# A change to a kernel

A Trainium2 kernel in raw Bass. Each change is traced through the code before it is run; then its result is given, and at the end why.

## The inputs

The reference program's inputs, by name, type and shape:

~~~text
x: float32 [32, 128, 256]
ctx_1024: float32 [32, 128, 256]
mask_BxS2_ik0: int32 [32, 128]
g_xattn: float32 [2]
g_ffn: float32 [2]
L0_ffn_W: float32 [256, 256]
L0_ffn_Wp: float32 [64, 256]
L0_ffn_bp: float32 [64]
L0_ffn_sim: float32 [64, 4]
L0_ffn_temp: float32 [1]
L0_ffn_Wd0: float32 [1, 256]
L0_ffn_Wu0: float32 [256, 1]
L0_ffn_Wd1: float32 [2, 256]
L0_ffn_Wu1: float32 [256, 2]
L0_ffn_Wd2: float32 [4, 256]
L0_ffn_Wu2: float32 [256, 4]
L0_ffn_Wd3: float32 [8, 256]
L0_ffn_Wu3: float32 [256, 8]
L1_xattn_Wq: float32 [256, 256]
L1_xattn_Wk: float32 [256, 256]
L1_xattn_Wv: float32 [256, 256]
L1_xattn_Wo: float32 [256, 256]
L1_ffn_router_w: float32 [256, 8]
L1_ffn_w_in: float32 [8, 256, 256]
L1_ffn_b_in: float32 [8, 256]
L1_ffn_w_out: float32 [8, 256, 256]
L1_ffn_b_out: float32 [8, 256]
~~~

## The kernel

This version passes the check below. Parts that the changes do not touch are left out, as marked.

~~~python
import itertools
import math
from contextlib import ExitStack
import concourse.bass as bass
from concourse import mybir
F32 = mybir.dt.float32
F16 = mybir.dt.float16
U32 = mybir.dt.uint32
I32 = mybir.dt.int32
ALU = mybir.AluOpType
ACT = mybir.ActivationFunctionType
AX = mybir.AxisListType.X
BATCH, S, D = 32, 128, 256
KT = D // 128
NP = BATCH // 2
HEADS, HD = 16, 16
PROJ = 64
RANKS = (1, 2, 4, 8)
NA = len(RANKS)
# ... lines 20 to 26 stand in the diff
SUB = BLK // 128
CAP = TOKENS + BLK
TILES = (TOP * TOKENS + NE * (BLK - 1)) // BLK
BLOCKS = SUB * TILES
SPARES = TILES - TOP * TOKENS // BLK
LEFT = BLOCKS * 128
XB, YB, CHUNK = 5, 5, 8
MORE, WIDER, GROUP = 9, 20, 3
WIDE = D + 1
LN_EPS = 1e-5
CLAMP_MAX = 4.605170185988092
C_BASE, C_K, C_V, C_Q, C_SMALL = 0, 256, 512, 768, 1024
C_ROUTER = C_SMALL + SMALL
WCOLS = C_ROUTER + NE
K_CAP, K_ID = 0, NE
K_TRI = K_ID + NE
K_THR = K_TRI + NE * NE
K_BLK = K_THR + NE * (TOKENS // 128)
EARLY, EARLY_PAIRS = 16, 12
STAGES = (8, EARLY_PAIRS, 14, NP)
PLANNED = EARLY + -(-(TILES - EARLY) // CHUNK) * CHUNK
KCOLS = K_BLK + PLANNED
def need(eng, sem, count):
    if count > 0:
        eng.wait_ge(sem, count)
def build(nc, x, ctx, mask, gates_in, temp, bp, sim, wall, wp, wu, wo, w_in, b_in, w_out, b_out, decay, eye, before,
          routing, y_rows_in, left_rows_in, out):
    st = ExitStack()
    with st:
        def sb(name, shape, dt=F32):
            return st.enter_context(nc.sbuf_tensor(name, shape, dt))
        def bank(name, dt=F32):
            return st.enter_context(nc.psum_tensor(name, [128, 512], dt))
        def sem(name):
            return st.enter_context(nc.semaphore(name))
        ident = sb("ident", [128, 128])
        ident16 = sb("ident16", [128, 128], F16)
        decay_t = sb("decay_t", [128, 128])
        w_hi = sb("w_hi", [128, KT, WCOLS], F16)
        w_lo = sb("w_lo", [128, KT, WCOLS], F16)
        wo_t = sb("wo_t", [128, KT, D])
        wu_f32 = sb("wu_f32", [128, D])
        wu_parts = sb("wu_parts", [128, D], F16)
        small_bias = sb("small_bias", [128, SMALL])
        gates_raw = sb("gates_raw", [128, 4])
        tanh_g = sb("tanh_g", [128, 4])
        mask_i = sb("mask_i", [128, BATCH], I32)
        keep_all = sb("keep_all", [128, BATCH])
        minus_half = sb("minus_half", [128, 8])
        adapter_id = sb("adapter_id", [128, 2, RSUM])
        adapter_wt = sb("adapter_wt", [128, 2, NA])
        wp_t = sb("wp_t", [PROJ, D])
        sim_t = sb("sim_t", [PROJ, NA])
        sim_sq = sb("sim_sq", [PROJ, NA])
        sim_inv = sb("sim_inv", [PROJ, NA])
        sim_n = sb("sim_n", [PROJ, NA])
        temp_t = sb("temp_t", [PROJ, 1])
        temp_e = sb("temp_e", [PROJ, 1])
        bp_col = sb("bp_col", [PROJ, 1])
        bp_wide = sb("bp_wide", [PROJ, 128])
        ones = sb("ones", [PROJ, 128])
        xs = sb("xs", [128, BATCH, D])
        route = sb("route", [128, KCOLS])
        before_t = sb("before_t", [128, 128], F16)
        ones16 = sb("ones16", [128, 128], F16)
        gate_all = sb("gate_all", [128, BATCH, TOP])
        rdiff = sb("rdiff", [128, BATCH, NE])
        picks = sb("picks", [128, BATCH * TOP, NE])
        y_rows = sb("y_rows", [128, NP, 2 * TOP])
        left_rows = sb("left_rows", [128, BLOCKS])
        zeros = sb("zeros", [128, WIDE])
        seen = sb("seen", [128, len(STAGES), NE])
        cuts = sb("cuts", [128, len(STAGES) + 1, NE])
        added = sb("added", [128, len(STAGES), NE])
        ahead = sb("ahead", [128, len(STAGES)])
        end = sb("end", [128, len(STAGES), NE])
        starts = sb("starts", [128, len(STAGES) * NE + 1])
        skip = sb("skip", [128, len(STAGES) * NE])
        capped = sb("capped", [128, 2 * NE + 1])
        used = sb("used", [128, 2, NE])
        caps = sb("caps", [128, NE])
        last_end = sb("last_end", [128, NE + 1])
        last_on = sb("last_on", [128, NE])
        early_room = sb("early_room", [128, 2 * NE * (2 * 128 * EARLY_PAIRS // BLK + NE) + EARLY * 3 * NE])
        row_sum = sb("row_sum", [128, PLANNED - EARLY])
        row_at = sb("row_at", [128, PLANNED - EARLY])
        last_sum = sb("last_sum", [128, PLANNED - EARLY])
        place = sb("place", [128, SUB])
        again = sb("again", [128, PLANNED - EARLY])
        is_again = sb("is_again", [128, TILES - EARLY, SUB])
        owner = sb("owner", [128, PLANNED - EARLY])
        table = sb("table", [1, len(LINES), PLANNED], I32)
        bout_t = sb("bout_t", [128, NE, D])
        def two(name, shape, dt=F32):
            return [sb(f"{name}{i}", shape, dt) for i in range(2)]
        pause_t = sb("pause_t", [128, 2])
        half_ones = sb("half_ones", [128, 2])
        win_hi = sb("win_hi", [128, NE, KT, D], F16)
        win_lo = sb("win_lo", [128, NE, KT, D], F16)
        wout_hi = sb("wout_hi", [128, NE, KT, D], F16)
        wout_lo = sb("wout_lo", [128, NE, KT, D], F16)
        w_stage = two("w_stage", [128, KT, D])
        bin_t = sb("bin_t", [128, NE, KT])
        outer, front, pairs = sb, ExitStack(), ExitStack()
        def sb(name, shape, dt=F32):
            return pairs.enter_context(nc.sbuf_tensor(name, shape, dt))
        def two(name, shape, dt=F32):
            return [sb(f"{name}{i}", shape, dt) for i in range(2)]
        def right(name, shape, dt=F32):
            return front.enter_context(nc.sbuf_tensor(name, shape, dt, side="right"))
        def right_two(name, shape, dt=F32):
            return [right(f"{name}{i}", shape, dt) for i in range(2)]
        LN = "ABCE"
        xn_e = [outer(f"xn_E{i}", [128, 2 * TOP, WIDE]) for i in range(2)]
        slot_u = [outer(f"slot_u{i}", [128, 2 * TOP], U32) for i in range(2)]
        xt_hi = {"E": sb("xt_hi_E", [128, KT, 256], F16)}
        xt_lo = {"E": sb("xt_lo_E", [128, KT, 256], F16)}
        stats = {"E": sb("stats_E", [128, 2, 6])}
        mv = {"E": two("mv_E", [128, 2, 2])}
        var = {"E": two("var_E", [128, 2])}
        rstd = {"E": two("rstd_E", [128, 2])}
        shift = {"E": two("shift_E", [128, 2])}
        parts = two("parts", [128, len(KINDS), KT, 256], F16)
        k_stack = two("k_stack", [128, 4, KT, 256], F16)
# ... lines 151 to 157 stand in the diff
        rindex = sb("rindex", [128, 2, 8], U32)
# ... lines 159 to 165 stand in the diff
        x1 = right_two("x1", [128, 2, D])
        moved = right("moved", [128, 2, D])
        ln_gain = right_two("ln_gain", [128, 2])
        for k in "ABC":
            stats[k] = right(f"stats_{k}", [128, 2, 6])
            mv[k] = right_two(f"mv_{k}", [128, 2, 2])
            var[k] = right_two(f"var_{k}", [128, 2])
            rstd[k] = right_two(f"rstd_{k}", [128, 2])
        xn = {k: right(f"xn_{k}", [128, 2, D]) for k in "BC"}
        for k in "BC":
            xt_hi[k] = right(f"xt_hi_{k}", [128, KT, 256], F16)
            xt_lo[k] = right(f"xt_lo_{k}", [128, KT, 256], F16)
        ct_hi = right("ct_hi", [128, KT, 256], F16)
        ct_lo = right("ct_lo", [128, KT, 256], F16)
        small = right("small", [128, 2, SMALL])
        square = right("square", [128, 2, PROJ])
        norm2 = right("norm2", [128, 2])
        norm2c = right("norm2c", [128, 2])
        inv_norm = right("inv_norm", [128, 2])
        lg = right("lg", [128, 2, NA])
        lmax = right("lmax", [128, 2])
        ldiff = right("ldiff", [128, 2, NA])
        lsig = right("lsig", [128, 2, NA])
        lsig_n = right("lsig_n", [128, 2, NA])
        lrec = right("lrec", [128, 2, NA])
        lexp = right("lexp", [128, 2, NA])
        lsum = right("lsum", [128, 2])
        ltop = right("ltop", [128, 2])
        lcode = right("lcode", [128, 2, NA])
        lwin = right("lwin", [128, 2])
        picked = right("picked", [128, 2, RSUM])
        down = right("down", [128, 2, RSUM])
# ... lines 198 to 206 stand in the diff
        h_f32 = several("h_f32", 2, [128, KT, BLK])
# ... lines 208 to 214 stand in the diff
        rrec = outer("rrec", [128, BATCH, NE])
        rexp = outer("rexp", [128, BATCH, NE])
        rsum = outer("rsum", [128, BATCH])
        rinv = outer("rinv", [128, BATCH])
        pick_exp = outer("pick_exp", [128, BATCH, TOP, NE])
        top_exp = outer("top_exp", [128, BATCH, TOP])
        y_got = [outer(f"y_got{i}", [128, 2, TOP * D]) for i in range(PICK_BUFS)]
        result = [outer(f"result{i}", [128, 2, D]) for i in range(PICK_BUFS)]
        xb = xb_ring + [outer(f"late_xb{i}", [128, SUB, WIDE]) for i in range(MORE)]
        names = ["R", "T", "J", "F", "G", "S0", "S1", "O"]
        P = {n: bank(f"ps_{n}") for n in names}
        bank_r = P["R"][:, :].rearrange("p (b d) -> p b d", b=2)
        bank_t = P["T"][:, :].rearrange("p (k b s) -> p k b s", k=KT, b=2)
        bank_j = P["J"][:, :].rearrange("p (k c) -> p k c", k=2)
        bank_f = P["F"][:, :].rearrange("p (b d) -> p b d", b=2)
        bank_g = P["G"]
        g_small = bank_g[:, 0:2 * SMALL].rearrange("p (b c) -> p b c", b=2)
        g_down = bank_g[:, G_DOWN:G_DOWN + 128].bitcast(F16).rearrange("p (b s) -> p b s", b=2)
        g_logits = bank_g[:, G_LOGITS:G_LOGITS + 2 * NE].rearrange("p (b e) -> p b e", b=2)
        g_rank = bank_g[:, G_RANK:G_RANK + 3 * NE].rearrange("p (b e) -> p b e", b=3)
        bank_s = [P[f"S{i}"][:, :].rearrange("p (n h s) -> p n h s", n=2, h=2) for i in range(2)]
        bank_av = P["O"][:, :].rearrange("p (k b s) -> p k b s", k=KT, b=2)
        bank_o = P["O"][:, :].rearrange("p (b d) -> p b d", b=2)
        tail_sums = [P[n][:, :].rearrange("p (b d) -> p b d", b=2) for n in ("O", "T", "R", "S1")]
        late_rows = bank_g[:, 0:SUB * (TILES - EARLY)]
        xb_banks = [P[n][:, :].rearrange("p (k s) -> p k s", k=KT) for n in ("R", "T")]
        hid_banks = [P[n][:, :].rearrange("p (k s) -> p k s", k=KT) for n in ("F", "S0")]
        y_banks = [P[n][:, :].rearrange("p (b d) -> p b d", b=SUB) for n in ("J", "S1")]
        s_gates = sem("gates_and_temperature_loaded")
        s_sim = sem("similarities_loaded")
        s_decay = sem("decay_loaded")
        s_ident = sem("identity_loaded")
        s_small_bias = sem("projection_bias_loaded")
        s_const = sem("constants_loaded")
        s_wkv = sem("key_value_weights_loaded")
        s_wrest = sem("small_query_weights_loaded")
        s_wbase = sem("base_weights_loaded")
        s_wo = sem("output_weights_loaded")
        s_wup = sem("adapter_ups_loaded")
        s_zero = sem("zeroed")
        s_iota = sem("iotas_made")
        s_set = sem("setup_vector_steps")
        s_set_p = sem("setup_pool_steps_and_pauses")
        s_set_t = sem("setup_products")
        s_set_a = sem("setup_scalar_steps")
        s_whi = sem("weights_hi_made")
        s_wlo = sem("weights_lo_made")
        s_x = [sem(f"x_and_then_late_blocks_loaded{i}") for i in range(2)]
        s_c = [sem("ctx_and_then_late_blocks_loaded"), sem("ctx_loaded1")]
        s_late = s_x + s_c[:1]
        s_stats = {k: sem(f"stats_{k}_made") for k in LN}
        s_aggr = {k: sem(f"mean_{k}_made") for k in LN}
        s_var = {k: sem(f"variance_{k}_made") for k in LN}
        s_rstd = {k: sem(f"rstd_{k}_made") for k in LN}
        s_shift = {"E": sem("shift_E_made")}
        s_xn = {k: sem(f"normed_{k}") for k in "BCE"}
        s_kv = sem("ctx_squared")
        s_scan = sem("running_sum_made")
        s_gain = sem("gain_A_made")
        s_moved = sem("sum_weighted")
        s_x1 = sem("x1_made")
        s_t = {k: sem(f"transposed_{k}") for k in "BCET"}
        s_hi = {k: sem(f"transposed_{k}_hi_copied") for k in "BCET"}
        s_lo = {k: sem(f"transposed_{k}_lo_copied") for k in "BCET"}
        s_small = sem("small_product_made")
        s_base = sem("base_product_made")
        s_small_got = sem("small_products_copied")
        s_square = sem("projection_squared")
        s_norm = sem("norm_clamped")
        s_inv = sem("inverse_norm_made")
        s_b = sem("adapter_gate_steps")
        s_lsig = sem("adapter_sigmoids_made")
        s_down = sem("gated_downs_split")
        s_down_t = sem("gated_downs_transposed")
        s_down_got = sem("transposed_downs_copied")
        s_up = sem("ups_added")
        s_x2 = sem("x2_made")
        s_part = {k: sem(f"{k}_product_made") for k in "kqv"}
        s_part_hi = {k: sem(f"{k}_hi_copied") for k in "kq"}
        s_part_lo = {k: sem(f"{k}_lo_copied") for k in "kq"}
# ... lines 295 to 299 left out
        s_pv = sem("values_weighted")
# ... lines 301 to 331 left out
        s_y_row = sem("output_rows_taken")
        s_y_out = sem("expert_output_made")
        s_y_kept = [sem(f"expert_output_scattered{i}") for i in range(YB)]
# ... lines 335 to 346 left out
        block = st.enter_context(nc.Block())
        def side(i):
# ... lines 349 to 351 left out
        def loaded(eng, i):
            if home(i) < XB:
                eng.wait_ge(s_xb[home(i)], 16 * sum(home(j) == home(i) for j in range(i + 1)))
            else:
                eng.wait_ge(s_late[(home(i) - XB) // GROUP], 16 * (NP // 2 + GROUP))
        def used_up_to(i):
            return max((j + 1 for j in range(i) if side(j) == side(i)), default=0)
# ... lines 359 to 376 left out
        def _(sp):
# ... lines 378 to 421 left out
            def load_block(i):
                n = home(i)
                if i == 0:
                    for k in "kqv":
                        sp.wait_ge(s_part[k], NP)
                    for x in range(2):
                        sp.wait_ge(s_scat[x], 16 * 2 * TOP * EARLY_PAIRS // 2)
                if i == EARLY:
                    for x in range(2):
                        sp.wait_ge(s_scat[x], 16 * 2 * TOP * NP // 2)
# ... lines 432 to 435 left out
                sp.dma_start(xb[n][:, :, :], store_x[bass.ds(row_at(i, 0), BLK), :]
                             .rearrange("(p b) c -> p b c", b=SUB))\
                    .then_inc(s_xb[n] if n < XB else s_late[(n - XB) // GROUP], 16)
            def load_outputs(n):
                k = n % PICK_BUFS
                need(sp, s_fin, 2 * (n + 1 - PICK_BUFS))
                if n == 0 or tiles_of(n) > tiles_of(n - 1):
                    for i in range(YB):
                        sp.wait_ge(s_y_kept[i], 16 * SUB * len(range(i, tiles_of(n), YB)))
                at = LEFT + 2 * n * TOP * 128
                if n < NP - 2:
                    sp.dma_start(y_got[k][:, :, :], store_y[at:at + 2 * TOP * 128]
                                 .rearrange("(b s k) d -> s b (k d)", b=2, k=TOP)).then_inc(s_got[k], 16)
                else:
                    for b in range(2):
                        sp.dma_start(y_got[k][:, b, :], store_y[at + b * TOP * 128:at + (b + 1) * TOP * 128]
                                     .rearrange("(s k) d -> s (k d)", k=TOP))\
                            .then_inc(s_got[k] if b == 0 else s_last_got[n - NP + 2], 16)
# ... lines 454 to 457 left out
            zero_rows = zeros[:, :].unsqueeze(1).broadcast_to([128, SUB, WIDE])
            def zero_first(e):
                sp.dma_start(store_x[CAP * e:CAP * e + BLK, :].rearrange("(b p) c -> p b c", b=SUB), zero_rows)\
                    .then_inc(s_pad, 16)
            def zero_spare(i):
                at = NE * CAP + BLK * i
                sp.dma_start(store_x[at:at + BLK, :].rearrange("(b p) c -> p b c", b=SUB), zero_rows)\
# ... lines 465 to 467 left out
            def load_weights(loaded, c, end):
                sp.dma_start(w_f32[:, :, c:end], walls[:, :, c:end]).then_inc(loaded, 16)
# ... lines 470 to 487 left out
            load_weights(s_wrest, C_Q, WCOLS)
# ... lines 489 to 689 left out
        def _(pool):
# ... lines 691 to 716 left out
            def keep_block(i, b):
                n = i % YB
                pool.wait_ge(s_y_out, i + 1)
                pool.indirect_dma_start(store_y, bass.IndirectOffsetOnAxis(y_row[n][:, b:b + 1], 0),
# ... lines 721 to 1014 left out
            pause()
            keep_block(31, 1)
            keep_block(32, 0)
            pause()
            keep_block(32, 1)
            keep_block(33, 0)
            pause()
            keep_block(33, 1)
            keep_block(34, 0)
            pause()
            keep_block(34, 1)
            keep_block(35, 0)
            pause()
            keep_block(35, 1)
            keep_block(36, 0)
            keep_block(36, 1)
            keep_block(37, 0)
            keep_block(37, 1)
            keep_block(38, 0)
            keep_block(38, 1)
        @block.scalar
        def _(act):
            act.dma_start(ident[:, :], eye).then_inc(s_ident, 16)
            act.dma_start(decay_t[:, :], decay).then_inc(s_decay, 16)
            act.dma_start(gates_raw[:, :], gates_in.partition_broadcast(128)).then_inc(s_gates, 16)
            act.dma_start(temp_t[:, :], temp.partition_broadcast(PROJ)).then_inc(s_gates, 16)
            act.dma_start(sim_t[:, :], sim).then_inc(s_sim, 16)
            act.dma_start(bp_col[:, :], bp.rearrange("(p a) -> p a", a=1)).then_inc(s_sim, 16)
            act.dma_start(wp_t[:, :], wp).then_inc(s_sim, 16)
            act.dma_start(small_bias[:, 0:PROJ], bp.partition_broadcast(128)).then_inc(s_small_bias, 16)
            def gates_tanh():
                act.wait_ge(s_gates, 32)
                act.activation(tanh_g[:, :], gates_raw[:, :], ACT.Tanh).then_inc(s_set_a, 1)
            def temperature_exp():
                act.wait_ge(s_set, 1)
                act.activation(temp_e[:, :], temp_e[:, :], ACT.Exp).then_inc(s_set_a, 1)
            def weights_hi(loaded, c, n):
                act.wait_ge(loaded, 16)
                act.activation(w_hi[:, :, c:c + n], w_f32[:, :, c:c + n], ACT.Copy).then_inc(s_whi, 1)
            def hi(k, p, dst):
                act.wait_ge(s_t[k], p + 1)
                act.activation(dst.rearrange("p k (b s) -> p k b s", b=2), bank_t, ACT.Copy).then_inc(s_hi[k], 1)
            def normed(k, p, src, dst):
                q = p % 2
                act.wait_ge(s_shift[k], p + 1)
                for b in range(2):
                    act.activation(dst(b), src(b), ACT.Identity, bias=shift[k][q][:, b:b + 1],
                                   scale=rstd[k][q][:, b:b + 1]).then_inc(s_xn[k], 1)
            def squared(p):
                q = p % 2
                act.wait_ge(s_c[q], 16 * (p // 2 + 1))
                need(act, s_scan, p - 1)
                act.activation(kv[q][:, :, :], c_in[q][:, :, :], ACT.Square).then_inc(s_kv, 1)
            def normed_e(p):
                need(act, s_scat[p % 2], 16 * 2 * TOP * (p // 2))
                normed("E", p, lambda b: xs[:, 2 * p + b:2 * p + b + 1, :].broadcast_to([128, TOP, D]),
                       lambda b: xn_e[p % 2][:, TOP * b:TOP * b + TOP, 0:D])
            def output_rows(p):
                need(act, s_scat[p % 2], 16 * 2 * TOP * (p // 2))
                if p == 0:
                    act.wait_ge(s_const, 16 * N_CONST)
                act.activation(xn_e[p % 2][:, :, D:WIDE], y_rows[:, p, :].unsqueeze(2), ACT.Copy).then_inc(s_y_col, 1)
            def hi_b(p):
                need(act, s_base, p)
                hi("B", p, xt_hi["B"][:, :, :])
            def hi_c(p):
                need(act, s_part["q"], p)
                hi("C", p, xt_hi["C"][:, :, :])
            def hi_e(p):
                need(act, s_logits, p)
                hi("E", p, xt_hi["E"][:, :, :])
            def hi_ctx(p):
                need(act, s_part["k"], p)
                need(act, s_part["v"], p)
                hi("T", p, ct_hi[:, :, :])
            def part_hi(k, p):
                q = p % 2
                act.wait_ge(s_part[k], p + 1)
                need(act, s_kept[k][q], 16 * (p // 2))
                act.activation(parts[q][:, 2 * "kq".index(k), :, :], bank_j, ACT.Copy).then_inc(s_part_hi[k], 1)
# ... lines 1095 to 1100 stand in the diff
                act.wait_ge(s_b, len(B_ORDER) * p + B_ORDER.index("diff") + 1)
                act.activation(lsig[:, :, :], ldiff[:, :, :], ACT.Sigmoid).then_inc(s_lsig, 1)
                act.activation(lsig_n[:, :, :], ldiff[:, :, :], ACT.Sigmoid, scale=-1.0).then_inc(s_lsig, 1)
            def copy_down(p):
                act.wait_ge(s_down_t, p + 1)
                need(act, s_up, p)
                act.activation(down_t[:, :, :], g_down, ACT.Copy).then_inc(s_down_got, 1)
            def spread_values(p):
                q = p % 2
                act.wait_ge(s_part["v"], p + 1)
                need(act, s_pv, 4 * (p - 1))
                if p < 2:
                    act.wait_ge(s_set, 8)
                    act.wait_ge(s_iota, N_IOTA - 2 + 2 * p)
                for b in range(2):
                    act.activation(v_wide[q][:, b, :, 0:4:3, :],
                                   bank_j[:, b, :].rearrange("p (n h d) -> p n h d", n=8, h=2),
                                   ACT.Copy, scale=keep_all[:, 2 * p + b:2 * p + b + 1]).then_inc(s_v_wide, 1)
            def copy_av(p):
                act.wait_ge(s_pv, 4 * (p + 1))
                need(act, s_o, p)
                act.activation(av[:, :, :, :], bank_av, ACT.Copy).then_inc(s_av, 1)
            def gate_ratios():
                act.wait_ge(s_e, len(E_ORDER) * NP)
                act.activation(rsig[:, :, :], rdiff[:, :, :], ACT.Sigmoid).then_inc(s_rsig, 1)
                act.activation(rsig_n[:, :, :], rdiff[:, :, :], ACT.Sigmoid, scale=-1.0).then_inc(s_rsig, 1)
            def keep_pair(n):
                k = n % PICK_BUFS
                act.wait_ge(s_fin, 2 * n + 2)
                act.dma_start(out[2 * n:2 * n + 2].rearrange("b s d -> s b d"), result[k][:, :, :])\
                    .then_inc(s_out[k], 16)
            def copy_x3(n):
                if n == TAIL:
                    act.wait_ge(s_av, NP)
                    act.wait_ge(s_x3, NP)
                elif n == TAIL + 1:
                    act.wait_ge(s_xb_lo, TILES - 1)
                elif n == TAIL + 2:
                    act.wait_ge(s_xb_lo, TILES)
                else:
                    act.wait_ge(s_y_out, TILES - 1)
                act.activation(tail_sums[n - TAIL], xs[:, 2 * n:2 * n + 2, :], ACT.Copy).then_inc(s_x3_copied, 1)
            def keep_batch(n, b):
                k = n % PICK_BUFS
                act.wait_ge(s_fin, 2 * n + 1 + b)
                act.dma_start(out[2 * n + b], result[k][:, b, :]).then_inc(s_out[k], 16)
            def copy_hi(i):
                q = i % 2
                act.wait_ge(s_xb_t, i + 1)
                if i >= 2:
                    act.wait_ge(s_h, i - 1)
                act.activation(xb_hi[q][:, :, :], xb_banks[side(i)], ACT.Copy).then_inc(s_xb_hi, 1)
            biases = bin_t[:, :, :].rearrange("p e m -> p (e m)")
            bias_at = plan_reader(act, "bias_at", KT * (NE - 1))
            def gelu(i):
                q, at = i % 2, bias_at(i)
                if i == 0:
                    act.wait_ge(s_eb, 32)
                if i >= 2:
                    act.wait_ge(s_h_lo, i - 1)
                act.wait_ge(s_h, i + 1)
                for m in range(KT):
                    act.activation(h_f32[q][:, m, :], hid_banks[side(i)][:, m, :], ACT.Gelu_apprx_tanh,
                                   bias=biases[:, bass.ds(at + m, 1)]).then_inc(s_gelu, 1)
            def hidden_hi(i):
                q = i % 2
                act.wait_ge(s_gelu, KT * (i + 1))
                if i >= 2:
                    act.wait_ge(s_y, i - 1)
                act.activation(h_hi[q][:, :, :], h_f32[q][:, :, :], ACT.Copy).then_inc(s_h_hi, 1)
            def matrix_hi(n):
                act.wait_ge(s_ew[n % 2], 16 * (n // 2 + 1))
                act.activation((win_hi, wout_hi)[n % 2][:, n // 2, :, :], w_stage[n % 2][:, :, :], ACT.Copy)\
                    .then_inc(s_ew_hi, 1)
            def small_weights_hi():
                act.wait_ge(s_set, 7)
                weights_hi(s_wrest, C_SMALL, WCOLS - C_SMALL)
            def identity_half():
                act.wait_ge(s_ident, 16)
                act.activation(ident16[:, :], ident[:, :], ACT.Copy).then_inc(s_set_a, 1)
# ... lines 1181 to 1673 left out
        def _(pe):
# ... lines 1675 to 1764 left out
            def weigh(p, m):
# ... lines 1766 to 1771 left out
                for h in range(2):
                    for g in range(4):
                        ins = pe.matmul(bank_av[32 * g:32 * g + 32, k, b, :],
                                        v_wide[q][:, b, 4 * k + g, 2 * h:2 * h + 2, :].rearrange("p a d -> p (a d)"),
                                        prob[m % PROBS][:, g, h, :], start=(h == 0), stop=(h == 1))
                ins.then_inc(s_pv, 1)
# ... lines 1778 to 1820 left out
            def transpose_block(i):
                n = home(i)
                loaded(pe, i)
                if i == 0:
                    pe.wait_ge(s_moved, 2 * NP)
                need(pe, s_xb_lo, used_up_to(i))
                for b in range(SUB):
                    for k in range(KT):
                        ins = pe.transpose(xb_banks[side(i)][:, k, 128 * b:128 * b + 128],
# ... lines 1830 to 1839 left out
            def layer1(i, m):
                q = i % 2
                if m == 0:
                    first_at[i] = copied(f"first_at{i}", weights_at(i))
                    if i == 0:
                        pe.wait_ge(s_ew_hi, 2 * NE)
                        pe.wait_ge(s_ew_lo, 2 * NE)
                        pe.wait_ge(s_x2, NP)
# ... lines 1848 to 1850 left out
                ins = split_mm(hid_banks[side(i)][:, m, :],
# ... lines 1852 to 1856 left out
            def layer2(i, b):
                q = i % 2
                if b == 0:
                    second_at[i] = copied(f"second_at{i}", weights_at(i))
                    if i == 0:
                        pe.wait_ge(s_part_lo["q"], NP)
                        pe.wait_ge(s_part_lo["k"], NP)
                        pe.wait_ge(s_v_wide, 2 * NP)
# ... lines 1865 to 1868 left out
                ins = split_mm(y_banks[side(i)][:, b, :], [(h_hi[q][:, k, cut], h_lo[q][:, k, cut]) for k in range(KT)],
                               [(second_hi[:, bass.ds(at + D * k, D)], second_lo[:, bass.ds(at + D * k, D)])
                                for k in range(KT)])
                if b == SUB - 1:
# ... lines 1873 to 1895 left out
            pe.wait_ge(s_wlo, 1)
            keys(None, 0)
            pe.wait_ge(s_wlo, 3)
            small_product(None, 0)
            pe.wait_ge(s_wlo, 1)
# ... lines 1901 to 1903 left out
            pe.wait_ge(s_wlo, 2)
# ... lines 1905 to 1910 left out
            pe.wait_ge(s_wlo, 4)
# ... lines 1912 to 1966 left out
            pe.wait_ge(s_wlo, 3)
# ... lines 1968 to 2525 left out
        def _(dve):
# ... lines 2527 to 2542 left out
            def weights_lo(n, c, w):
                dve.wait_ge(s_whi, n)
                dve.tensor_tensor(w_lo[:, :, c:c + w], w_f32[:, :, c:c + w], w_hi[:, :, c:c + w], ALU.subtract)\
                    .then_inc(s_wlo, 1)
# ... lines 2547 to 2745 left out
            full_rows = const(K_THR, NE * (TOKENS // 128)).rearrange("p (e j u) -> p e j u", e=NE, u=SUB)[:, :, :, 0]
# ... lines 2747 to 2846 left out
            def final_plan():
# ... lines 2848 to 2932 left out
                yield
                after(24)
                step(dve.tensor_tensor(again[:, :], row_at[:, :], last_sum[:, :], ALU.subtract))
                after(23)
                step(dve.tensor_scalar(table[:, LINES.index("weights_at"), EARLY:PLANNED], owner[0:1, :], float(KT * D),
                                       None, ALU.mult))
                yield
                after(23)
                step(dve.tensor_scalar(table[:, LINES.index("bias_at"), EARLY:PLANNED], owner[0:1, :], float(KT),
                                       None, ALU.mult))
                yield
                after(23)
                step(dve.tensor_scalar(table[:, LINES.index("out_bias_at"), EARLY:PLANNED], owner[0:1, :], float(D),
                                       None, ALU.mult))
                yield
                after(26)
                dve.wait_ge(s_set, 10)
                step(dve.tensor_tensor(is_again[:, :, :], place[:, :].unsqueeze(1).broadcast_to([128, late, SUB]),
                                       again[:, 0:late].unsqueeze(2).broadcast_to([128, late, SUB]), ALU.is_lt))
                yield
                after(30)
                step(dve.scalar_tensor_tensor(out=late_rows, in0=is_again[:, :, :].rearrange("p i b -> p (i b)"),
                                              scalar=float(AGAIN), in1=left_rows[:, SUB * EARLY:], op0=ALU.mult,
                                              op1=ALU.add))
                yield
            def choice_gates():
                def step(ins):
                    ins.then_inc(s_gate, 1)
                def after(n):
                    dve.wait_ge(s_gate, n)
                dve.wait_ge(s_rsig, 2)
                step(dve.reciprocal(rrec[:, :, :], rsig_n[:, :, :]))
                yield
                after(1)
                step(dve.tensor_tensor(rexp[:, :, :], rsig[:, :, :], rrec[:, :, :], ALU.mult))
                yield
                after(2)
                step(dve.tensor_reduce(rsum[:, :], rexp[:, :, :], AX, ALU.add))
                yield
                step(dve.tensor_tensor(pick_exp[:, :, :, :], picks[:, :, :].rearrange("p (b k) e -> p b k e", k=TOP),
                                       rexp[:, :, :].unsqueeze(2).broadcast_to([128, BATCH, TOP, NE]), ALU.mult))
                yield
                after(3)
                step(dve.reciprocal(rinv[:, :], rsum[:, :]))
                yield
                after(4)
                step(dve.tensor_reduce(top_exp[:, :, :], pick_exp[:, :, :, :], AX, ALU.add))
                yield
                after(6)
                step(dve.tensor_tensor(gate_all[:, :, :], top_exp[:, :, :], rinv[:, :].unsqueeze(2)
                                       .broadcast_to([128, BATCH, TOP]), ALU.mult))
                yield
                after(7)
                step(dve.tensor_scalar(gate_all[:, :, :], gate_all[:, :, :], tanh_g[:, 3:4], None, ALU.mult))
                yield
            def copy_lo(i):
                q = i % 2
                dve.wait_ge(s_xb_hi, i + 1)
                if i >= 2:
                    dve.wait_ge(s_h, i - 1)
                dve.tensor_tensor(xb_lo[q][:, :, :], xb_banks[side(i)], xb_hi[q][:, :, :], ALU.subtract)                    .then_inc(s_xb_lo, 1)
            def take_rows(i):
                n = i % YB
                loaded(dve, i)
                if i >= YB:
                    dve.wait_ge(s_y_kept[n], 16 * SUB * (i // YB))
                if i == EARLY:
                    dve.wait_ge(s_plan, EARLY_STEPS + 1 + PLAN_STEPS)
                dve.tensor_tensor(y_row[n][:, :].unsqueeze(2), xb[home(i)][:, :, D:WIDE],
                                  (left_rows[:, SUB * i:SUB * i + SUB] if i < EARLY else
                                   late_rows[:, SUB * (i - EARLY):SUB * (i - EARLY) + SUB]).unsqueeze(2), ALU.max).then_inc(s_y_row, 1)
            def hidden_lo(i):
                q = i % 2
                dve.wait_ge(s_h_hi, i + 1)
                if i >= 2:
                    dve.wait_ge(s_y, i - 1)
                dve.tensor_tensor(h_lo[q][:, :, :], h_f32[q][:, :, :], h_hi[q][:, :, :], ALU.subtract)                    .then_inc(s_h_lo, 1)
            out_biases = bout_t[:, :, :].rearrange("p e d -> p (e d)")
            out_bias_at = plan_reader(dve, "out_bias_at", D * (NE - 1))
            def add_bias(i):
# ... lines 3013 to 3018 stand in the diff
                dve.tensor_tensor(y_out[n][:, :, :], y_banks[side(i)], out_biases[:, bass.ds(at, D)].unsqueeze(1)
                                  .broadcast_to([128, SUB, D]), ALU.add).then_inc(s_y_out, 1)
            def add_first(n, b):
                k = n % PICK_BUFS
                if n >= NP - 2 and b == 1:
                    dve.wait_ge(s_last_got[n - NP + 2], 16)
                else:
                    dve.wait_ge(s_got[k], 16 * (n // PICK_BUFS + 1))
                if n == 0 and b == 0:
                    dve.wait_ge(s_gate, 8)
                if n >= PICK_BUFS:
                    dve.wait_ge(s_out[k], 16 * (n // PICK_BUFS))
                if n >= TAIL:
                    dve.wait_ge(s_x3_copied, n - TAIL + 1)
                at, to = (xs[:, 2 * n + b, :], result[k][:, b, :]) if n < TAIL else (tail_sums[n - TAIL][:, b, :],) * 2
                dve.scalar_tensor_tensor(out=to, in0=y_got[k][:, b, 0:D], scalar=gate_all[:, 2 * n + b, 0:1],
                                         in1=at, op0=ALU.mult, op1=ALU.add).then_inc(s_half, 1)
            def add_second(n, b):
                k = n % PICK_BUFS
                dve.wait_ge(s_half, 2 * n + 1 + b)
                half = result[k][:, b, :] if n < TAIL else tail_sums[n - TAIL][:, b, :]
                dve.scalar_tensor_tensor(out=result[k][:, b, :], in0=y_got[k][:, b, D:TOP * D],
                                         scalar=gate_all[:, 2 * n + b, 1:2], in1=half, op0=ALU.mult,
                                         op1=ALU.add).then_inc(s_fin, 1)
            def add_pair(n):
                if n < NP - 2:
                    add_first(n, 0)
                    add_first(n, 1)
                    add_second(n, 0)
                    add_second(n, 1)
                else:
                    for b in range(2):
                        add_first(n, b)
                        add_second(n, b)
            early, final, gates = early_plan(), final_plan(), choice_gates()
            def matrix_lo(n):
                dve.wait_ge(s_ew_hi, n + 1)
                dve.tensor_tensor((win_lo, wout_lo)[n % 2][:, n // 2, :, :], w_stage[n % 2][:, :, :],
                                  (win_hi, wout_hi)[n % 2][:, n // 2, :, :], ALU.subtract).then_inc(s_ew_lo, 1)
            def similarities():
                dve.wait_ge(s_set_t, 1)
                dve.tensor_scalar(sim_sq[:, :], P["O"][0:PROJ, 0:NA], 1e-24, None, ALU.max).then_inc(s_set, 1)
                dve.tensor_scalar(bp_wide[:, :], ones[:, :], bp_col[:, 0:1], None, ALU.mult).then_inc(s_set, 1)
            def scaled_similarities():
                dve.wait_ge(s_set_p, 2)
                dve.wait_ge(s_set_a, 2)
                dve.scalar_tensor_tensor(out=sim_n[:, :], in0=sim_t[:, :], scalar=temp_e[:, 0:1], in1=sim_inv[:, :],
                                         op0=ALU.mult, op1=ALU.mult).then_inc(s_set, 1)
            def small_weights():
                dve.wait_ge(s_set_t, 2)
                dve.wait_ge(s_wrest, 16)
                for k in range(KT):
                    ins = dve.tensor_copy(w_f32[:, k, C_SMALL + PROJ + RSUM:C_ROUTER], P["O"][:, 8 * k:8 * k + NA])
                ins.then_inc(s_set, 1)
                dve.tensor_copy(small_bias[:, PROJ + RSUM:SMALL], P["O"][:, 16:16 + NA]).then_inc(s_set, 1)
                dve.wait_ge(s_small_bias, 16)
            def constants():
                dve.wait_ge(s_const, 16 * N_CONST)
                dve.tensor_scalar(keep_all[:, :], mask_i[:, :], 0, None, ALU.not_equal).then_inc(s_set, 1)
                dve.wait_ge(s_set_a, 4)
                dve.tensor_tensor(wu_parts[64:96, :], wu_f32[64:96, :], wu_parts[64:96, :], ALU.subtract)\
                    .then_inc(s_set, 1)
                dve.scalar_tensor_tensor(out=place[:, :], in0=left_rows[:, 0:1].broadcast_to([128, SUB]), scalar=float(SUB),
                                         in1=const(K_BLK, SUB), op0=ALU.mult, op1=ALU.add).then_inc(s_set, 1)
            blank_tiles()
            statistics_a(0)
            means("A", 0)
            variances("A", 0)
            statistics_a(1)
            gain(0)
            means("A", 1)
            clamp_temperature()
            variances("A", 1)
            moves(0)
            square_similarities()
            gain(1)
            make_x1(0)
            similarities()
            statistics_b(0)
            means("B", 0)
# ... lines 3099 to 3105 left out
            weights_lo(3, C_SMALL, WCOLS - C_SMALL)
# ... lines 3107 to 4175 left out
ON_SP, TAIL, CLOSE = 10, NP - 4, TILES - 3
# ... lines 4177 to 4179 left out
def kernel(**inputs):
# ... lines 4181 to 4197 left out
    arrays = {
# ... lines 4199 to 4207 left out
        .reshape(128, NP, 2 * TOP).astype(f),
# ... lines 4209 to 4220 left out
~~~

## The check

Each version is built for the chip and then run in the instruction-level simulator with its race detector on. The run must end, and the outputs must be finite and agree with the reference within bounds. A version can fail by a data race, a semaphore race, a deadlock, NaN or inf, wrong values, a read of memory that it has not written, or a refusal by the build. The simulator fills memory that was never written with NaN and refuses most reads of bytes that still belong to an earlier tile.

## Change 1, to the kernel above

~~~diff
--- before.py
+++ after.py
@@ -20,7 +20,7 @@
 RSUM = sum(RANKS)
 SMALL = PROJ + RSUM + NA
 NE = 8
-PROBS = 2
+PROBS = 4
 TOP = 2
 TOKENS = BATCH * S
 BLK = 256
@@ -151,7 +151,7 @@
         q_blank = two("q_stack", [128, HEADS * 128])
         q_stack = [q[:, :].bitcast(F16).rearrange("p (h g k c) -> p h g k c", h=2, g=4, k=KT) for q in q_blank]
         v_wide = two("v_wide", [128, 2, 8, 4, HD])
-        prob = [sb(f"prob{i}", [128, 4, 2, 128]) for i in range(PROBS)]
+        prob = [sb(f"prob{i}", [128, 4, 2, 128]) for i in range(2)]
         av = sb("av", [128, KT, 2, 128])
         rl = sb("rl", [128, 2, NE])
         rmax = sb("rmax", [128, 2, 8])
@@ -159,7 +159,6 @@
         both = sb("both", [128, 2, NE], F16)
         rank = two("rank", [128, 3, NE])
         pick_row = sb("pick_row", [128, 2, TOP, NE])
-        w_f32 = right("w_f32", [128, KT, WCOLS])
         x_in = right_two("x_in", [128, 2, D])
         c_in = right_two("c_in", [128, 2, D])
         kv = right_two("kv", [128, 2, D])
@@ -198,9 +197,14 @@
         down_g = right("down_g", [128, 2, RSUM])
         down_parts = right("down_parts", [128, 2, 128], F16)
         down_t = right("down_t", [128, 2, 128], F16)
+        setup = ExitStack()
+        w_f32 = setup.enter_context(nc.sbuf_tensor("w_f32", [128, KT, WCOLS], F32, side="right"))
+        setup.close()
+        prob += [right(f"prob{i}", [128, 4, 2, 128]) for i in range(2, PROBS)]
         front.close()
         def several(name, n, shape, dt=F32):
             return [st.enter_context(nc.sbuf_tensor(f"{name}{i}", shape, dt, side="right")) for i in range(n)]
+        y_row = several("y_row", YB, [128, SUB], U32)
         xb_ring = several("xb", XB, [128, SUB, WIDE])
         xb_hi = several("xb_hi", 2, [128, KT, BLK], F16)
         xb_lo = several("xb_lo", 2, [128, KT, BLK], F16)
@@ -208,7 +212,6 @@
         h_hi = several("h_hi", 2, [128, KT, BLK], F16)
         h_lo = several("h_lo", 2, [128, KT, BLK], F16)
         y_out = several("y_out", YB, [128, SUB, D])
-        y_row = several("y_row", YB, [128, SUB], U32)
         pairs.close()
         rsig = outer("rsig", [128, BATCH, NE])
         rsig_n = outer("rsig_n", [128, BATCH, NE])
@@ -1095,6 +1098,8 @@
             def sigmoids(p, m, n):
                 act.wait_ge(s_score[n], 4 * p + m + 1)
                 need(act, s_pv, 4 * p + m + 1 - PROBS)
+                if p == 0 and m == 2:
+                    act.wait_ge(s_wlo, 4)
                 act.activation(prob[m % PROBS][:, 2 * n:2 * n + 2, :, :], bank_s[n], ACT.Sigmoid,
                                scale=float(HD) ** -0.5).then_inc(s_prob[n], 1)
             def gate_sigmoids(p):
@@ -3013,6 +3018,8 @@
                 n, at = i % YB, out_bias_at(i)
                 if i == 0:
                     dve.wait_ge(s_eb, 32)
+                if i == YB - 1:
+                    dve.wait_ge(s_pv, 4 * NP)
                 if i >= YB:
                     dve.wait_ge(s_y_kept[n], 16 * SUB * (i // YB))
                 dve.wait_ge(s_y, i + 1)
~~~

### Trace

**Step 1. The diff, hunk by hunk.**
- `PROBS` goes from 2 to 4. It sets the slot index `prob[m % PROBS]` in `sigmoids` and `weigh`, and a count on `s_pv`.
- The left allocation keeps `prob0` and `prob1` by a literal 2.
- `w_f32` leaves the outer end of the right side.
- `w_f32` is allocated after `down_t` on a new stack, `setup`, which closes; `prob2` and `prob3` then take its bytes. `y_row` becomes the first late right buffer.
- The old `y_row` line goes away.
- `sigmoids` gains a wait on `s_wlo` at p=0, m=2.
- `add_bias` gains a wait on `s_pv` at i=4.

**Step 2. Sizes and space.** `SMALL` = 64+15+4 = 83 and `WCOLS` = 1024+83+8 = 1115. `w_f32` takes 2·1115·4 = 8920 bytes per partition. Each `prob` takes 4·2·128·4 = 4096, so the two new ones take 8192. They fit inside the bytes `w_f32` gave back, so the right-hand peak does not grow. The left side still holds two `prob` buffers. No sum needs forming. `setup.close()` frees the innermost right buffer before the next is taken, and `front.close()` still unwinds in reverse.

**Step 3. Map of the right side, bytes from the edge, no padding.** Front: `x_in` 0–4096, `c_in` to 8192, `kv` to 12288, `x1` to 16384, `moved` to 18432, gains and statistics to 18784, `xn_B`/`xn_C` to 22880, the four `xt` buffers to 26976, `ct_hi`/`ct_lo` to 29024, `small` to 29688, `square` to 30200, gate scratch to 30480, `picked`/`down`/`down_g` to 30840, `down_parts` to 31352, `down_t` to 31864. Then `w_f32` to 40784, or `prob2` to 35960 and `prob3` to 40056.

Late: `y_row` 0–40, `xb` to 10320, `xb_hi` to 12368, `xb_lo` to 14416, `h_f32` to 18512, `h_hi` to 20560, `h_lo` to 22608, `y_out0` to 24656, then 26704, 28752, 30800, and `y_out4` 30800–32848.

So `y_out4` lies on `down_g`, `down_parts`, `down_t` and the first 984 bytes of `prob2`. `prob3` meets no late buffer. Rounding each buffer to 32 bytes adds some 240 bytes to the late side and also moves the front outward. `y_out3` still stops short of `prob2`.

**Step 4. Slot reuse in `prob`.** `need(act, s_pv, 4 * p + m + 1 - PROBS)` now gives, at p=0, counts −3..0, hence no wait, and four distinct slots are first filled. At p=1, m=0 it waits for 1, which is `weigh(0,0)`, the previous reader of slot 0. At p=7, m=2 it waits for 27 = 4·6+3, `weigh(6,2)`. At p=15, m=3 it waits for 60, `weigh(14,3)`. The increment sits on the last matmul of `weigh`, and the Trainium skill's TensorE page states that matmuls finish in program order. Each reader of a slot has finished before its next write, and both sides use `m % PROBS`.

**Step 5. Does the weaker `s_pv` wait expose anything else?** `spread_values` has its own `need(act, s_pv, 4 * (p - 1))`; `copy_av` has `act.wait_ge(s_pv, 4 * (p + 1))`. The sigmoid's read of `bank_s[n]` is announced by `s_prob[n]`, whose counting is unchanged. The lines where scores wait on it are left out. The release of `bank_s` has never depended on the slot count as printed: `s_prob` follows the read itself.

**Step 6. `prob2` on `w_f32`.** The first write is `sigmoids(0,2,n)`. Printed accesses to `w_f32`: the SP loads, the DVE copy in `small_weights`, ACT's `weights_hi`, and DVE's `weights_lo`, which waits on `s_whi` and increments `s_wlo`. Does 4 cover all of them? The columns split as keys/values, query, small and base; the highest wait PE shows is `pe.wait_ge(s_wlo, 4)`, so four subtractions fit. The call list is partly left out. DVE is the last reader of each piece, and its increment comes on completion. `prob3` is written at m=3, after the same ACT queue has passed this wait.

Could the wait block for ever? Scores of pair 0 need q of pair 0, which needs `x2`, hence base, small, key and query weights. By the time `s_score` reaches 3 every split is already needed, so `s_wlo` 4 adds no new cycle.

**Step 7. Shifted late buffers against front buffers.** `load_block(0)` waits for `s_part[k] >= NP` for k, q and v, and for the scatters of 12 pairs. `take_rows(0)` writes `y_row` only after `loaded(dve, 0)`, so it stands behind that DMA's completion. The q product of pair 15 follows the normed C, `x2`, the ups, `down_t`, `down_parts`, the gate scratch, `small`, `x1`, `moved`, `kv` and `x_in`. The k and v products cover `ct` and `c_in`. `xb_hi`, `h_f32`, `h_hi`, `h_lo` and `y_out` come further along the block chain. All of the named front data are upstream of those counts, so the new offsets stay ordered. The exception is `prob2`, which is attention data.

**Step 8. `y_out4` on `prob2`.** Block 0 may start with only 12 pairs scattered, so attention of pairs 14 and 15 may still be running; q finishing does not cover it. The first write of `y_out4` is `add_bias(4)`, and `if i == YB - 1: dve.wait_ge(s_pv, 4 * NP)` waits for 64, the full count (16 pairs × 4). The last reader of `prob2` is `weigh(15,2)`, count 63. Later `y_out4` writes at i=9, 14 follow on the same queue. The write of `prob2` precedes its `weigh`, so it is covered as well.

**Step 9. Can that wait deadlock?** DVE stops at `add_bias(4)` until `weigh(15,3)` finishes. That needs bank O free, so it needs the result of pair 14 taken, a DVE step, if such a step stood later than `add_bias(4)` there would be a cycle. The call order on DVE and PE is left out. Printed hints: `layer2(0)` already waits for `s_part_lo` at NP and `s_v_wide` at 2·NP, so pair 15's operands are made before block 0's output. Block 4 comes four blocks after that, and blocks start only after E work of pair 11 has been scattered. This makes a cycle unlikely though not excluded.

**Step 10. Legality.** `prob2` and `prob3` are float32 SBUF tiles of the same shape, written by ScalarE and read by TensorE; only the address differs. `y_row` keeps its type and shape.

**Step 11. Weighing.** The riskiest new access is `y_out4` over `prob2`, closed by `dve.wait_ge(s_pv, 4 * NP)`; next is `prob2` over `w_f32`, closed by `act.wait_ge(s_wlo, 4)`. The remaining doubt is the unseen DVE order around `add_bias(4)`, a possible hang. The forecast is a pass.

Verdict before the run: it passes the check (chance of passing: 80 in 100).

### Result

The version passed the check.

## Why change 1 passed

A near version failed with a data race:

~~~text
RaceCondition: Single-core race (core 0)
WRITE(prob2) without proper synchronization with prior op WRITE(y_row1) which is DVE instruction #1145, but this WRITE is only synchronized with DVE instructions through #1143.
Prior Instruction I-12238 : DVE TensorTensor wait:S[block_loaded1]>=16 out=[dt.uint32@y_row1_set:[[2, 128], [1, 2]]] in=[dt.float32@xb1_set+256:[[514, 128], [257, 2]], dt.float32@left_rows_set+2:[[78, 128], [1, 2]]] op=AluOpType.max  update:S[output_rows_taken]++1
[cut]
~~~

From that version to this one:

~~~diff
--- before.py
+++ after.py
@@ -205,4 +205,5 @@
         def several(name, n, shape, dt=F32):
             return [st.enter_context(nc.sbuf_tensor(f"{name}{i}", shape, dt, side="right")) for i in range(n)]
+        y_row = several("y_row", YB, [128, SUB], U32)
         xb_ring = several("xb", XB, [128, SUB, WIDE])
         xb_hi = several("xb_hi", 2, [128, KT, BLK], F16)
@@ -212,5 +213,4 @@
         h_lo = several("h_lo", 2, [128, KT, BLK], F16)
         y_out = several("y_out", YB, [128, SUB, D])
-        y_row = several("y_row", YB, [128, SUB], U32)
         pairs.close()
         rsig = outer("rsig", [128, BATCH, NE])
@@ -3019,4 +3019,6 @@
                 if i == 0:
                     dve.wait_ge(s_eb, 32)
+                if i == YB - 1:
+                    dve.wait_ge(s_pv, 4 * NP)
                 if i >= YB:
                     dve.wait_ge(s_y_kept[n], 16 * SUB * (i // YB))
~~~

The easiest break was in the late right-side buffers that land on `prob2`, which ACT keeps filling for the last pairs while the first blocks already run. `load_block(0)` waits for all of `s_part`, and for the scatters of only `EARLY_PAIRS` pairs, not for `s_pv`.

In the near version `y_row` was allocated last. Unpadded, it sat at bytes 32808 to 32848 from the edge, inside `prob2` (31864 to 35960). `take_rows(1)` wrote `y_row1` after `block_loaded1` alone. A later sigmoid write to `prob2` knew DVE only through #1143 while that write was #1145, as the message says.

Allocating `y_row` first puts it at 0 to 40, on `x_in`, which is finished by the `s_part` waits. Only `y_out4` (30800 to 32848) still meets `prob2`, by 984 bytes. `dve.wait_ge(s_pv, 4 * NP)` at `i == YB - 1` holds its first write until the 64th `weigh`. The message does not name `y_out4`; a version with the move but without that wait was not run.

The rule, from the message and the code: a write to bytes that another engine used before needs a wait that follows the earlier user's access.

`w_f32` under `prob2` is covered by `act.wait_ge(s_wlo, 4)`.

On a chip. No chip run of this version is shown, and a pass in the simulator leaves that open.

The trace in hindsight. Step 8 took up `y_out4` on `prob2`, closed by the full count 64. Step 3 placed `y_row` at 0 to 40, which is the move that removed the near version's race, though the trace did not say why it was needed.

Recounted: the front ends at 31864, `prob2` at 35960, `y_out4` at 32848, and the slot counts 1, 27 and 60 agree with `weigh`.

Step 6's claim that four splits cover every access, and step 7's chain for the front data, rest partly on left-out lines. Step 9 is a likelihood over unseen DVE and PE order. The pass settles, for the simulator, the possible hang of step 9 and the cover of `w_f32`.

To carry over. When a buffer moves into bytes that later buffers reuse, lay out both sides in bytes and check that each overlapping late writer waits for the last user of the old buffer; a gate on another product's count covers it only when that last use is upstream of that count.
